# A change to a kernel

A Trainium2 kernel in Tile for eight cores. Each change is traced through the code before it is run; then its result is given, and at the end why.

## The inputs

From the reference program:

~~~python
kernel_name = 'mk_seq_preln_d2_jaxref_r4_616591'
~~~

The reference program's inputs, by name, type and shape, before any split over the cores:

~~~text
L0_attn_x: bfloat16 [4, 512, 1024]
L0_ffn_W_base: bfloat16 [1024, 1024]
L0_ffn_b_base: bfloat16 [1024]
L0_ffn_W_gate: bfloat16 [8, 1024]
L0_ffn_A: bfloat16 [8, 16, 1024]
L0_ffn_B: bfloat16 [8, 1024, 16]
L1_attn_wq_a: bfloat16 [256, 1024]
L1_attn_q_a_ln_w: bfloat16 [256]
L1_attn_wq_b: bfloat16 [4096, 256]
L1_attn_wkv_a: bfloat16 [128, 1024]
L1_attn_kv_a_ln_w: bfloat16 [64]
L1_attn_wkv_b: bfloat16 [6144, 64]
L1_attn_wo: bfloat16 [1024, 4096]
L1_ffn_W: bfloat16 [1024, 1024]
L1_ffn_b: bfloat16 [1024]
L1_ffn_A: bfloat16 [8, 16, 1024]
L1_ffn_B: bfloat16 [8, 1024, 16]
L1_ffn_router_W: bfloat16 [8, 1024]
L1_ffn_router_b: bfloat16 [8]
~~~

## The kernel

This version passes the check below.

~~~python
import contextlib
import math
import ml_dtypes
import numpy as np
import concourse.bass as bass
from concourse import mybir
from concourse.libnrt import PhysicalAddress
from concourse.replica_groups import get_dma_mask_from_physical, logical_to_physical_core_id
BF = mybir.dt.bfloat16
FH = mybir.dt.float16
F32 = mybir.dt.float32
I32 = mybir.dt.int32
ACT = mybir.ActivationFunctionType
ALU = mybir.AluOpType
AX = mybir.AxisListType
C4 = 11
GROUP = [list(range(8))]
SM_SCALE = 128 ** -0.5 * (0.1 * math.log(128.0) + 1.0) ** 2
W8 = ("core_a", "core_b", "hbm")
def input_shard_spec():
    return {
        "L0_ffn_W_base": (W8, None),
        "L0_ffn_W_gate": (None, W8),
        "L0_ffn_A": (None, None, W8),
        "L0_ffn_B": (None, W8, None),
        "L1_attn_wq_a": (None, W8),
        "L1_attn_wkv_a": (None, W8),
        "L1_attn_wq_b": (W8, None),
        "L1_attn_wkv_b": (W8, None),
        "L1_attn_wo": (None, W8),
        "L1_ffn_W": (W8, None),
        "L1_ffn_A": (None, None, W8),
        "L1_ffn_B": (None, W8, None),
        "L1_ffn_router_W": (None, W8),
    }
def _rope_tables():
    dim, base, factor = 64, 10000.0, 128.0
    def corr(r):
        return dim * math.log(2048 / (r * 2 * math.pi)) / (2 * math.log(base))
    low = max(math.floor(corr(32.0)), 0)
    high = min(math.ceil(corr(1.0)), dim - 1)
    hi = high + 0.001 if low == high else float(high)
    ramp = np.clip((np.arange(dim // 2, dtype=np.float32) - low) / (hi - low), 0.0, 1.0)
    keep = 1.0 - ramp
    extra = 1.0 / base ** (np.arange(0, dim, 2, dtype=np.float32) / dim)
    inv = extra / factor * (1.0 - keep) + extra * keep
    fr = np.outer(np.arange(512, dtype=np.float32), inv)
    emb = np.concatenate([fr, fr], -1)
    return np.cos(emb).astype(np.float32), np.sin(emb).astype(np.float32)
def _tables():
    p = np.arange(128)
    pairs = [(n, m) for n in range(4) for m in range(n, 4)]
    selg = np.zeros((128, 10, 64), np.float32)
    for k, (n, m) in enumerate(pairs):
        for lh in range(2):
            for c in {n * 4 + m, m * 4 + n}:
                selg[lh * 64:(lh + 1) * 64, k, lh * 32 + c] = 1.0
    perm = np.zeros((64, 64), np.float32)
    for j in range(32):
        perm[2 * j, j] = 1.0
        perm[2 * j + 1, j + 32] = 1.0
    rot = np.concatenate([-perm[:, 32:], perm[:, :32]], 1)
    pm = np.zeros((128, 192), np.float32)
    pm[:64, :64] = np.eye(64)
    pm[64:, 64:128] = perm
    pm[64:, 128:] = rot
    cb = np.concatenate([np.eye(128), pm, selg.reshape(128, 640)], 1).astype(ml_dtypes.bfloat16)
    m64 = np.zeros((128, 4, 16), np.float32)
    par = np.zeros((128, 128), np.float32)
    for i in range(128):
        h, q = i // 16, i % 16
        m64[i, h // 2, q] = 1.0
        par[i, (h % 2) * 64:(h % 2) * 64 + 64] = 1.0
    selr = np.zeros((128, 16), np.float32)
    selr[p, p % 16] = 1.0
    ch = np.concatenate([np.eye(128), m64.reshape(128, 64), par, selr], 1).astype(np.float16)
    pair = np.zeros((128, 128), np.float32)
    pair[p, p % 64] = 0.5
    pair[p, p % 64 + 64] = 0.5
    i2 = np.zeros((128, 2), np.float32)
    i2[:2] = np.eye(2)
    cf = np.concatenate([pair, i2], 1).astype(np.float32)
    cos, sin = _rope_tables()
    pf = np.zeros((8, 128, 386), np.float32)
    mk = np.zeros((8, 128, 128), np.float32)
    q = p % 16
    for r in range(8):
        pos = np.tile(8 * np.arange(64) + r, 2)
        pf[r, :64, 0:128] = 1.0
        pf[r, 64:, 0:128] = cos[pos].T
        pf[r, :64, 128:256] = sin[pos].T
        pf[r, 64:, 128:256] = sin[pos].T
        pf[r, :, 256:320] = cos[pos]
        pf[r, :, 320:384] = sin[pos]
        inr = ((pos >= 179) & (pos < 511)).astype(np.float32)
        for n2 in range(2):
            pf[r, n2 * 64:(n2 + 1) * 64, 384 + n2] = inr[:64]
        for rk in range(8):
            for ck in range(16):
                bad = (ck > q) | ((ck == q) & (rk > r))
                mk[r, :, rk * 16 + ck] = np.where(bad, 1e30, 0.0)
    return cb, ch, cf, pf, mk.astype(ml_dtypes.bfloat16)
def kernel(tc, ins, outs):
    nc = tc.nc
    out = outs[0]
    pid = nc.partition_id()
    cb_np, ch_np, cf_np, pf_np, mk_np = _tables()
    cb_d, ch_d, cf_d = nc.inline_tensor(cb_np, "tab_cb"), nc.inline_tensor(ch_np, "tab_ch"), nc.inline_tensor(cf_np, "tab_cf")
    pf_d, mk_d = nc.inline_tensor(pf_np, "tab_pf"), nc.inline_tensor(mk_np, "tab_mk")
    V, S, G, T = nc.vector, nc.scalar, nc.gpsimd, nc.tensor
    def bc(ap, shape):
        return ap.to_broadcast(shape)
    with tc.sbuf_pool(name="keep", bufs=1) as kp, tc.psum_pool(name="ps", bufs=2) as ps, \
            tc.sbuf_pool(name="wk", bufs=2) as wk:
        def ps_s():
            return ps.tile([128, 512], F32, name="s", tag="s", bufs=3)
        def ps_a(shape, dt):
            return ps.tile(shape, dt, name="a", tag="a")
        def ps_o(shape, dt=F32):
            return ps.tile(shape, dt, name="o", tag="o", bufs=1)
        def ps_f(shape, dt=F32):
            return ps.tile(shape, dt, name="f", tag="f", bufs=2)
        def c4(dt, cols, name):
            return wk.tile([128, cols], dt, name=name, tag="c4", bufs=C4)
        gr = kp.tile([128, 1024], FH, name="gr")
        w0 = kp.tile([128, 8, 1288], BF, name="w0")
        qa = kp.tile([128, 8, 448], BF, name="qa")
        wq = kp.tile([128, 8, 2, 768], FH, name="wq")
        wov = kp.tile([128, 8, 2, 1024], FH, name="wov")
        w1 = kp.tile([128, 8, 1288], BF, name="w1")
        kall = kp.tile([128, 2, 8, 128], FH, name="kall")
        rall = kp.tile([2, 2, 8, 8], F32, name="rall")
        e16 = kp.tile([128, 8192], BF, name="e16")
        won = e16[:, 0:4096].rearrange("p (b v) -> p b v", b=8)
        woT = e16[:, 4096:8192].rearrange("p (h d) -> p h d", h=4)
        yall = [e16[:].rearrange("p (r d) -> p r d", r=8),
                wq[:].rearrange("p r a f -> p (r a f)")[:, 0:8192].bitcast(BF).rearrange("p (r d) -> p r d", r=8)]
        kp2 = [gr[:].rearrange("p (a k) -> p a k", a=8), w0[:].rearrange("p r f -> p (r f)")[:, 4096:5120].bitcast(FH).rearrange("p (a k) -> p a k", a=8)]
        oT = w0[:].rearrange("p r f -> p (r f)")[:, 0:4096].bitcast(FH).rearrange("p (t h k) -> p t h k", t=2, h=16)
        cb = kp.tile([128, 960], BF, name="cb")
        ch = kp.tile([128, 336], FH, name="ch")
        cf = kp.tile([128, 130], F32, name="cf")
        pf = kp.tile([128, 386], F32, name="pf")
        mk = kp.tile([128, 128], BF, name="mk")
        x = kp.tile([128, 2, 1024], F32, name="x")
        idb, pmx, selg = cb[:, 0:128], cb[:, 128:320], cb[:, 320:960].rearrange("p (k c) -> p k c", k=10)
        idh, m64, par = ch[:, 0:128], ch[:, 128:192], ch[:, 192:320]
        selr, pairm, id2 = ch[:, 320:336], cf[:, 0:128], cf[0:2, 128:130]
        cosq, sinq, cosk, sink = pf[:, 0:128], pf[:, 128:256], pf[:, 256:320], pf[:, 320:384]
        def rsqrt(dst, src, eps, k):
            q_ = wk.tile([128, 4, 4], F32, name="rsq", bufs=6)
            v, y, a, z = (q_[:, j, 0:k] for j in range(4))
            V.tensor_scalar(v, src, eps, 256.0, op0=ALU.add, op1=ALU.mult)
            V.tensor_scalar(y.bitcast(I32), v.bitcast(I32), -0.5, 1597463007.0, op0=ALU.mult, op1=ALU.add)
            for src_, dst_, cst in ((y, z, 3.0), (z, dst, 12.0)):
                if k == 1:
                    V.scalar_tensor_tensor(a, v, src_, src_, op0=ALU.mult, op1=ALU.mult)
                else:
                    V.tensor_tensor(a, v, src_, op=ALU.mult)
                    V.tensor_tensor(a, a, src_, op=ALU.mult)
                V.scalar_tensor_tensor(dst_, a, cst, src_, op0=ALU.subtract, op1=ALU.mult)
        with tc.collective(replica_groups=GROUP, sems=14,
                           shared_outs=[t[:] for t in (gr, w0, qa, wq, wov, w1, kall, rall, e16)]) as cc:
            sems = list(cc.sems)
            def bcast(k, dst, src, pat):
                inc = cc.remote_dma_broadcast_einops(dst, src, remote_sem=sems[k], repeat=pat)
                cc.wait_inc(sems[k], inc, acquire=[dst])
            xA = c4(BF, 2048, "xA")[:].rearrange("p (n l) -> p n l", n=4)
            xB = c4(BF, 2048, "xB")[:].rearrange("p (t l) -> p t l", t=2)
            xv = ins["L0_attn_x"].rearrange("b (c r) l -> r c b l", r=8)[bass.ds(pid, 1)].rearrange("o c b l -> (o c) b l")
            for lh in range(2):
                (nc.sync, nc.scalar)[lh].dma_start(out=xA[lh * 64:(lh + 1) * 64], in_=xv[:, :, lh * 512:(lh + 1) * 512])
            warm = kp.tile([1, 1], F32, name="warm")
            G.memset(warm[:], 0.0)
            S.activation(warm[:], warm[:], ACT.Exp)
            nc.sync.dma_start(out=cf[:], in_=cf_d[:, :])
            nc.sync.dma_start(out=cb[:], in_=cb_d[:, :])
            nc.sync.dma_start(out=ch[:], in_=ch_d[:, :])
            n0 = c4(BF, 1664, "n0")
            n1 = c4(BF, 1536, "n1")
            n2_ = c4(BF, 2048, "n2")
            W0n, A0n, B0n, qan, kan = n0[:, 0:1024], n0[:, 1024:1152], n0[:, 1152:1280], n0[:, 1280:1536], n0[:, 1536:1664]
            W1n, A1n, B1n, gn = n1[:, 0:1024], n1[:, 1024:1152], n1[:, 1152:1280], n1[0:8, 1280:1536]
            qbn, qrhs, wvn = n2_[:, 0:1024], n2_[:, 1024:1792], n2_[:, 1792:2048]
            qan, gn = qan.rearrange("p (b d) -> p b d", b=2), gn.rearrange("p (b d) -> p b d", b=2)
            qbn, qrhs, wvn = qbn.rearrange("p (h d) -> p h d", h=4), qrhs.rearrange("p (h d) -> p h d", h=4), wvn.rearrange("p (h d) -> p h d", h=4)
            nc.sync.dma_start(out=W0n, in_=ins["L0_ffn_W_base"][:, :])
            nc.sync.dma_start(out=A0n, in_=ins["L0_ffn_A"].rearrange("e r d -> (e r) d"))
            nc.sync.dma_start(out=gn[:, 0], in_=ins["L0_ffn_W_gate"][:, :])
            nc.sync.dma_start(out=gn[:, 1], in_=ins["L1_ffn_router_W"][:, :])
            xvt = xv.rearrange("c (t n) l -> c n t l", n=2)
            for k in range(2):
                nc.sync.dma_start(out=xB[k * 64:(k + 1) * 64], in_=xvt[:, k])
            G.memset(qrhs, 0.0)
            wkvb = ins["L1_attn_wkv_b"].rearrange("(h p) d -> p h d", p=192)
            nc.sync.dma_start(out=qrhs[0:64, :, 0:64], in_=wkvb[0:64])
            nc.sync.dma_start(out=wvn, in_=wkvb[64:192])
            qw16 = kp.tile([128, 2], BF, name="qw16")
            nc.sync.dma_start(out=qw16[:], in_=ins["L1_attn_q_a_ln_w"].rearrange("(b p) -> p b", p=128))
            nc.sync.dma_start(out=won, in_=ins["L1_attn_wo"].rearrange("(b p) v -> p b v", p=128))
            bia = kp.tile([1, 2, 1024], BF, name="bia")
            nc.sync.dma_start(out=bia[:, 0], in_=ins["L0_ffn_b_base"][:].unsqueeze(0))
            nc.sync.dma_start(out=bia[:, 1], in_=ins["L1_ffn_b"][:].unsqueeze(0))
            nc.sync.dma_start(out=pf[:], in_=pf_d[bass.ds(pid, 1)].rearrange("o p f -> (o p) f"))
            nc.sync.dma_start(out=mk[:], in_=mk_d[bass.ds(pid, 1)].rearrange("o p f -> (o p) f"))
            kw16 = kp.tile([128, 64], BF, name="kw16")
            nc.sync.dma_start(out=kw16[:], in_=ins["L1_attn_kv_a_ln_w"][:].unsqueeze(0).to_broadcast([128, 64]))
            rb16 = kp.tile([2, 8], BF, name="rb16")
            nc.sync.dma_start(out=rb16[:], in_=ins["L1_ffn_router_b"][:].unsqueeze(0).to_broadcast([2, 8]))
            nc.sync.dma_start(out=W1n, in_=ins["L1_ffn_W"][:, :])
            nc.sync.dma_start(out=A1n, in_=ins["L1_ffn_A"].rearrange("e r d -> (e r) d"))
            nc.sync.dma_start(out=B1n.rearrange("p (e r) -> p e r", e=8), in_=ins["L1_ffn_B"].rearrange("e o r -> o e r"))
            rb8 = kp.tile([2, 8], F32, name="rb8")
            G.tensor_scalar(rb8[:], rb16[:], 0.125, None, op0=ALU.mult)
            win = kp.tile([128, 2], FH, name="win")
            G.tensor_copy(win[:], pf[:, 384:386])
            for h in range(4):
                G.tensor_copy(qrhs[64:128, h, 64:192], pmx[64:128, 64:192])
            ones = kp.tile([1, 128], BF, name="ones")
            G.memset(ones[:], 1.0)
            lhz = kall[:].rearrange("p t r k -> p (t r k)")[:, 0:512]
            V.memset(lhz, 0.0)
            def keep_warm(n, src):
                pz = ps_s()
                for _ in range(n):
                    T.matmul(pz[:], src[:, 0:128], src, start=True, stop=True, skip_group_check=True)
            keep_warm(12, lhz)
            ET = mybir.EngineType
            whole = contextlib.ExitStack()
            whole.enter_context(tc.manual_schedule(engines={ET.Pool}))
            early = contextlib.ExitStack()
            early.enter_context(tc.manual_schedule(engines={ET.PE}))
            st = wk.tile([128, 4, 6], F32, name="st", bufs=1)
            mv = wk.tile([128, 4, 2], F32, name="mv", bufs=1)
            me = wk.tile([128, 4, 2], F32, name="me", bufs=1)
            jk = wk.tile([128, 512], FH, name="jk", tag="pp", bufs=4)
            for n in (2, 3):
                S.activation(jk[:], xA[:, n], ACT.Identity, scale=1.0 / 512, accum_out=me[:, n, 0:1])
                S.activation(jk[:], xA[:, n], ACT.Square, scale=512.0 ** -0.5, accum_out=me[:, n, 1:2])
            nc.scalar.dma_start(out=B0n.rearrange("p (e r) -> p e r", e=8), in_=ins["L0_ffn_B"].rearrange("e o r -> o e r"))
            nc.scalar.dma_start(out=qan, in_=ins["L1_attn_wq_a"].rearrange("(b p) d -> p b d", p=128))
            nc.scalar.dma_start(out=kan, in_=ins["L1_attn_wkv_a"][:, :])
            nc.scalar.dma_start(out=qbn, in_=ins["L1_attn_wq_b"].rearrange("(h p) d -> p h d", p=128))
            for n in range(2):
                V.bn_stats(st[:, n], xA[:, n])
                V.bn_aggr(mv[:, n], st[:, n])
            V.tensor_copy(me[:, 0:2, 0], mv[:, 0:2, 0])
            V.tensor_tensor(me[:, 0:2, 1], mv[:, 0:2, 0], mv[:, 0:2, 0], op=ALU.mult)
            V.tensor_tensor(me[:, 0:2, 1], me[:, 0:2, 1], mv[:, 0:2, 1], op=ALU.add)
            pst = ps_o([128, 8])
            T.matmul(pst[:], pairm, me[:].rearrange("p n k -> p (n k)"), start=True, stop=True)
            keep_warm(7, cb[:, 320:832])
            mr = wk.tile([128, 4, 2], F32, name="mr", bufs=1)
            V.tensor_copy(mr[:], pst[:].rearrange("p (n k) -> p n k", k=2))
            m2 = wk.tile([128, 4], F32, name="m2", bufs=1)
            V.tensor_tensor(m2[:], mr[:, :, 0], mr[:, :, 0], op=ALU.mult)
            V.tensor_tensor(m2[:], mr[:, :, 1], m2[:], op=ALU.subtract)
            rsqrt(mr[:, :, 1], m2[:], 1e-5, 4)
            V.scalar_tensor_tensor(m2[:], mr[:, :, 0], -1.0, mr[:, :, 1], op0=ALU.mult, op1=ALU.mult)
            hA = c4(FH, 2048, "hA")[:].rearrange("p (n l) -> p n l", n=4)
            psg = ps_o([64, 512])
            prods = []
            for n in range(3, -1, -1):
                w = 4 - n
                if n < 2:
                    S.activation(hA[:, n], xA[:, n], ACT.Identity, scale=mr[:, n, 1:2], bias=m2[:, n:n + 1])
                else:
                    V.tensor_scalar(hA[:, n], xA[:, n], mr[:, n, 0:1], mr[:, n, 1:2], op0=ALU.subtract, op1=ALU.mult)
                prod = c4(FH, 2048, "prod")[:].rearrange("p (j l) -> p j l", j=4)
                for j0 in range(0, w, 2):
                    j1 = min(j0 + 2, w) if n == 0 else w
                    if j0 < 2 or n == 0:
                        (G if n == 3 else V).tensor_tensor(prod[:, j0:j1], bc(hA[:, n:n + 1], [128, j1 - j0, 512]), hA[:, n + j0:n + j1], op=ALU.mult)
                base = sum(4 - j for j in range(n))
                prods.append([(selg[:, base + j], prod[:, j]) for j in range(w)])
            early.close()
            early.enter_context(tc.manual_schedule(engines={ET.PE, ET.DVE, ET.Activation}))
            mms = prods[1] + prods[2] + prods[0] + prods[3]
            for k, (sel_, prod_) in enumerate(mms):
                T.matmul(psg[:], sel_, prod_, start=(k == 0), stop=(k == 9))
            gs = wk.tile([128, 1024], FH, name="gs", tag="pp", bufs=4)
            for lh in range(2):
                S.activation(gs[0:16, lh * 512:(lh + 1) * 512], psg[lh * 32:lh * 32 + 16], ACT.Copy, scale=512.0 ** -0.5)
            bcast(0, gr[:], gs[0:16, :], "R p f -> S (R p) f")
            hT = c4(FH, 2048, "hT")[:].rearrange("p (a j n c) -> p a j n c", a=2, j=4, n=4)
            for j in range(4):
                pt = ps_a([128, 4, 2, 64], FH)
                for n in range(4):
                    T.transpose(pt[:, n].rearrange("p a c -> p (a c)"), hA[:, n, j * 128:(j + 1) * 128], idh)
                S.copy(hT[:, :, j].rearrange("p a n c -> p n a c"), pt[:])
            s1 = c4(BF, 1288, "s1")
            pt = ps_a([128, 1024], BF)
            for b in range(8):
                T.transpose(pt[:, b * 128:(b + 1) * 128], W0n[:, b * 128:(b + 1) * 128], idb)
            S.copy(s1[:, 0:1024], pt[:])
            pt = ps_a([128, 1024], BF)
            T.transpose(pt[:, 0:128], B0n, idb)
            T.transpose(pt[:, 128:256], A0n, idb)
            T.transpose(pt[:, 256:264], gn[:, 0], idb[0:8, 0:8])
            T.transpose(pt[:, 264:272], gn[:, 1], idb[0:8, 0:8])
            V.tensor_copy(s1[:, 1024:1288], pt[:, 0:264])
            bcast(1, w0[:], s1[:, 0:1288], "R p f -> S p R f")
            s5 = c4(BF, 1288, "s5")
            V.tensor_copy(s5[:, 1280:1288], pt[:, 264:272])
            s2 = c4(BF, 448, "s2")
            pt = ps_a([128, 1024], BF)
            for b in range(2):
                T.transpose(pt[:, b * 128:(b + 1) * 128], qan[:, b], idb)
            S.copy(s2[:, 0:256], pt[:, 0:256])
            pk = ps_a([128, 192], F32)
            T.matmul(pk[:], kan, pmx, start=True, stop=True)
            V.tensor_copy(s2[:, 256:448], pk[:])
            bcast(2, qa[:], s2[:], "R p f -> S p R f")
            qw = kp.tile([128, 2], F32, name="qw")
            V.tensor_scalar(qw[:], qw16[:], -SM_SCALE, None, op0=ALU.mult)
            def prep_wq():
                s3 = c4(FH, 1536, "s3")[:].rearrange("p (a f) -> p a f", a=2)
                for lb in range(2):
                    pq, pr_ = ps_s(), ps_a([128, 256], F32)
                    for h in range(4):
                        lw = qbn[:, h, lb * 128:(lb + 1) * 128]
                        T.matmul(pq[:, h * 128:(h + 1) * 128], lw, qrhs[:, h, 0:128], start=True, stop=True)
                        T.matmul(pr_[:, h * 64:64 + h * 64], lw, qrhs[:, h, 128:192], start=True, stop=True)
                    S.activation(s3[:, lb, 0:512], pq[:], ACT.Copy, scale=qw[:, lb:lb + 1])
                    S.activation(s3[:, lb, 512:768], pr_[:], ACT.Copy, scale=qw[:, lb:lb + 1])
                bcast(3, wq[:], s3, "R p a f -> S p R a f")
            s4_, WT = [], {}
            def prep_wov_t(h, copy=True):
                pt = WT[h] = (ps_f if h < 2 else ps_a)([128, 1024], BF)
                for b in range(8):
                    T.transpose(pt[:, b * 128:(b + 1) * 128], won[:, b, h * 128:(h + 1) * 128], idb)
                if copy:
                    prep_wov_c(h)
            def prep_wov_c(h):
                S.copy(woT[:, h], WT[h][:])
            def prep_wov_m(pr, *halves):
                if pr == 0:
                    s4_.append(c4(FH, 2048, "s4")[:].rearrange("p (a f) -> p a f", a=2))
                for half in halves:
                    po = ps_f([128, 512])
                    for hh in range(2):
                        T.matmul(po[hh * 64:(hh + 1) * 64, :], wvn[:, pr * 2 + hh],
                                 woT[:, pr * 2 + hh, half * 512:(half + 1) * 512], start=True, stop=True)
                    S.copy(s4_[0][:, pr, half * 512:(half + 1) * 512], po[:])
            def prep_w1():
                pt = ps_a([128, 1024], BF)
                for b in range(8):
                    T.transpose(pt[:, b * 128:(b + 1) * 128], W1n[:, b * 128:(b + 1) * 128], idb)
                S.copy(s5[:, 0:1024], pt[:])
                pt = ps_a([128, 1024], BF)
                T.transpose(pt[:, 0:128], B1n, idb)
                T.transpose(pt[:, 128:256], A1n, idb)
                V.tensor_copy(s5[:, 1024:1280], pt[:, 0:256])
            pg = ps_o([128, 8, 16])
            for b in range(8):
                T.matmul(pg[:, b], gr[:, b * 128:(b + 1) * 128], selr, start=True, stop=True)
            gv = pg[:].rearrange("p b (m n) -> p b n m", m=4)
            mx = wk.tile([128, 8, 4], F32, name="mx", bufs=1)
            V.tensor_reduce(mx[:], gv, axis=AX.X, op=ALU.max)
            e = wk.tile([128, 2, 8, 16], F32, name="e", bufs=1)
            em = lambda k: e[:, k].rearrange("p b (m n) -> p b m n", m=4)
            en = lambda k: e[:, k].rearrange("p b (m n) -> p b n m", m=4)
            V.tensor_tensor(em(0), pg[:].rearrange("p b (m n) -> p b m n", m=4), bc(mx[:].unsqueeze(2), [128, 8, 4, 4]), op=ALU.subtract)
            S.activation(e[:, 0], e[:, 0], ACT.Exp)
            prep_wq()
            se = wk.tile([128, 8, 4], F32, name="se", bufs=1)
            V.tensor_reduce(se[:], en(0), axis=AX.X, op=ALU.add)
            V.reciprocal(se[:], se[:])
            V.tensor_tensor(em(1), em(0), bc(se[:].unsqueeze(2), [128, 8, 4, 4]), op=ALU.mult)
            V.tensor_scalar(e[:, 1, :, 0:16:5], e[:, 1, :, 0:16:5], 1.0, None, op0=ALU.add)
            P2 = wk.tile([128, 8, 16, 2], FH, name="P2", bufs=1)
            for d in range(2):
                V.tensor_copy(P2[:, :, :, d], e[:, 1])
            prep_wov_t(0)
            prep_wov_t(1)
            hTv = hT.rearrange("p a j n c -> p (a j) n c")
            st0 = [wk.tile([128, 2, 6], F32, name="lnst", bufs=4) for _ in range(2)]
            PM = []
            for b in range(8):
                if b % 4 == 0:
                    PM.append([ps_s() if b == 0 else ps_f([128, 512]) for t in range(2)])
                    for t in range(2):
                        T.matmul(PM[-1][t][:], idb, xB[:, t, b * 128:b * 128 + 512], start=True, stop=False, skip_group_check=True)
                bb, pm_ = b % 4, PM[b // 4]
                tmp = wk.tile([128, 1024], FH, name="tmp", tag="pp", bufs=4)
                (G if b == 3 else V).tensor_tensor(tmp[:].rearrange("p (m n c d) -> p (m n) c d", m=4, n=4, d=2).rearrange("p (m n) c d -> p m n (c d)", m=4).rearrange("p m n (c d) -> p m n c d", d=2),
                                bc(P2[:, b].rearrange("p (m n) d -> p m n d", m=4).unsqueeze(3), [128, 4, 4, 32, 2]),
                                bc(hTv[:, b].unsqueeze(2), [128, 4, 4, 64]).rearrange("p m n (c d) -> p m n c d", d=2), op=ALU.mult)
                tv = tmp[:].rearrange("p (m t k) -> p m t k", m=4, t=2)
                for t in range(2):
                    for m in range(4):
                        T.matmul(pm_[t][:, bb * 128:(bb + 1) * 128], tv[:, m, t], idh, start=False, stop=(m == 3), skip_group_check=True)
            def msg_out(t, b2):
                V.bn_stats(st0[t][:, b2], PM[b2][t][:])
                S.copy(x[:, t, b2 * 512:(b2 + 1) * 512], PM[b2][t][:])
            prep_wov_t(2, False)
            prep_wov_t(3, False)
            keep_warm(7, cb[:, 320:832])
            msg_out(0, 0)
            prep_wov_c(2)
            msg_out(0, 1)
            prep_wov_c(3)
            def norm_stats(ts, s_):
                k_ = len(ts)
                mv_ = wk.tile([128, 4, 2], F32, name="lnmv", bufs=4)
                for j, t in enumerate(ts):
                    V.bn_aggr(mv_[:, j * 2:j * 2 + 2, 0], s_[t][:])
                rsqrt(mv_[:, 0:k_, 1], mv_[:, 1:k_ * 2:2, 0], 1e-5, k_)
                V.scalar_tensor_tensor(mv_[:, 2:2 + k_, 1], mv_[:, 0:k_ * 2:2, 0], -1.0, mv_[:, 0:k_, 1], op0=ALU.mult, op1=ALU.mult)
                return [(mv_[:, j * 2:j * 2 + 1, 0], mv_[:, j:j + 1, 1], mv_[:, 2 + j:3 + j, 1]) for j in range(k_)]
            def norm_apply(t, sc):
                lt = c4(FH, 2048, "lnh")
                S.activation(lt[:, 640:1024], x[:, t, 640:1024], ACT.Identity, scale=sc[1], bias=sc[2])
                V.tensor_scalar(lt[:, 0:640], x[:, t, 0:640], sc[0], sc[1], op0=ALU.subtract, op1=ALU.mult)
                return lt
            def transpose_h(h_, hT_):
                p0, p1 = ps_a([128, 5, 128], FH), ps_a([128, 3, 128], FH)
                for b_ in range(8):
                    T.transpose(p0[:, b_] if b_ < 5 else p1[:, b_ - 5], h_[:, b_ * 128:(b_ + 1) * 128], idh)
                V.tensor_copy(hT_[:, 0:5], p0[:])
                S.copy(hT_[:, 5:8], p1[:])
            def layer_norm_b(lt):
                h_, hT_ = lt[:, 0:1024], lt[:, 1024:2048].rearrange("p (b k) -> p b k", b=8)
                transpose_h(h_, hT_)
                return hT_
            st_ = {}
            def ffn0_gate(t, h1):
                pl = ps_o([128, 136])
                for b in range(8):
                    T.matmul(pl[:], h1[:, b], w0[:, b, 1152:1288], start=(b == 0), stop=(b == 7))
                st_[t] = [pl]
            def ffn0_route(t):
                pl, = st_[t]
                lg = wk.tile([128, 4, 8], F32, name="lg", bufs=4)
                lg0, m8, ge, rw = (lg[:, j] for j in range(4))
                V.tensor_copy(lg0, pl[:, 128:136])
                V.max(m8, lg0)
                V.tensor_scalar(ge, lg0, m8[:, 1:2], None, op0=ALU.is_ge)
                V.tensor_scalar(lg0, lg0, m8[:, 0:1], None, op0=ALU.subtract)
                S.activation(lg0, lg0, ACT.Exp)
                V.tensor_tensor(rw, lg0, ge, op=ALU.mult)
                sm = wk.tile([128, 1], F32, name="sm", bufs=4)
                V.tensor_reduce(sm[:], rw, axis=AX.X, op=ALU.add)
                V.reciprocal(sm[:], sm[:])
                V.tensor_scalar(rw, rw, sm[:], None, op0=ALU.mult)
                tw = wk.tile([128, 2, 128], FH, name="tw")
                V.tensor_tensor(tw[:, 0].rearrange("p (e r) -> p e r", e=8), pl[:, 0:128].rearrange("p (e r) -> p e r", e=8),
                                bc(rw.unsqueeze(2), [128, 8, 16]), op=ALU.mult)
                st_[t] = [tw]
            F0 = {}
            def ffn0_base(t, half, b0, b1, h1):
                if b0 == 0:
                    F0[t, half] = ps_s()
                    T.matmul(F0[t, half][:], ones[:], bia[:, 0, half * 512:(half + 1) * 512], start=True, stop=False)
                for b in range(b0, b1):
                    T.matmul(F0[t, half][:], h1[:, b], w0[:, half * 4:half * 4 + 4, b * 128:(b + 1) * 128], start=False, stop=False)
            def ffn0_mix(t):
                tw, = st_[t]
                pt = ps_a([128, 128], FH)
                T.transpose(pt[:], tw[:, 0], idh)
                S.copy(tw[:, 1], pt[:])
            def ffn0_lora(t, half):
                T.matmul(F0[t, half][:], st_[t][0][:, 1], w0[:, half * 4:half * 4 + 4, 1024:1152], start=False, stop=True)
            def ffn0_out(t, half):
                hs = slice(half * 512, (half + 1) * 512)
                V.tensor_tensor(x[:, t, hs], F0[t, half][:], x[:, t, hs], op=ALU.add)
                V.bn_stats(st1[t][:, half], x[:, t, hs])
            def lat_mm(h2):
                pl = ps_f([128, 448])
                for b in range(8):
                    T.matmul(pl[:], h2[:, b], qa[:, b], start=(b == 0), stop=(b == 7))
                return pl
            def lat_a(t, pl):
                k1 = wk.tile([128, 2, 64], F32, name="k1", bufs=1)
                V.tensor_tensor(k1[:, 0], pl[:, 320:384], cosk, op=ALU.mult)
                V.tensor_tensor(k1[:, 1], pl[:, 384:448], sink, op=ALU.mult)
                ss = wk.tile([128, 4], F32, name="ss")
                sj = wk.tile([128, 256], FH, name="sj", bufs=1)
                S.activation(sj[:, 0:64], pl[:, 256:320], ACT.Square, scale=1.0 / 8, accum_out=ss[:, 0:1])
                S.activation(sj[:], pl[:, 0:256], ACT.Square, scale=1.0 / 16, accum_out=ss[:, 1:2])
                nat = wk.tile([128, 384], FH, name="nat", bufs=1)
                V.tensor_tensor(nat[:, 64:128], k1[:, 0], k1[:, 1], op=ALU.add)
                rsqrt(ss[:, 2:4], ss[:, 0:2], 1e-6, 2)
                V.scalar_tensor_tensor(nat[:, 0:64], pl[:, 256:320], ss[:, 2:3], kw16[:], op0=ALU.mult, op1=ALU.mult)
                S.activation(nat[:, 128:384], pl[:, 0:256], ACT.Copy, scale=ss[:, 3:4])
                st_[2 + t] = nat
            LK = {}
            def send_keys(t):
                bcast(6 + t, kall[:, t], LK[t][:, 0], "R p f -> S p R f")
            def lat_b(t):
                nat = st_[2 + t]
                lat = wk.tile([128, 3, 128], FH, name="lat")
                pk_, pt = ps_o([128, 128], FH), ps_a([128, 2, 128], FH)
                T.transpose(pk_[:], nat[:, 0:128], idh)
                V.tensor_copy(lat[:, 0], pk_[:])
                LK[t] = lat
                if t == 0:
                    send_keys(0)
                for j in range(2):
                    T.transpose(pt[:, j], nat[:, (j + 1) * 128:(j + 2) * 128], idh)
                S.copy(lat[:, 1:3], pt[:])
                return lat[:, 1:3]
            def queries(t, hg, ql):
                qt = c4(FH, 2048, "qt")
                q = qt[:, 0:1024].rearrange("p (a h q) -> p h a q", a=8, h=8)
                t2 = qt[:, 1024:1536]
                v = lambda ap, n: ap.rearrange("p (h a q) -> p h a q", h=n, a=8)
                b4 = lambda ap, n: bc(ap.rearrange("p (a q) -> p a q", a=8).unsqueeze(1), [128, n, 8, 16])
                hold = {}
                def main_pe(rr):
                    pq = hold[rr] = ps_f([128, 512])
                    for h in range(4):
                        for lb in range(2):
                            T.matmul(pq[:, h * 128:(h + 1) * 128], wq[:, hg * 2 + rr, lb, h * 128:(h + 1) * 128], ql[:, lb], start=(lb == 0), stop=(lb == 1))
                def main_v(rr):
                    V.tensor_tensor(q[:, rr * 4:rr * 4 + 4], v(hold[rr][:], 4), b4(cosq, 4), op=ALU.mult)
                def rot_pe():
                    pq = hold[2] = ps_f([128, 512])
                    for k in range(4):
                        for lb in range(2):
                            T.matmul(pq[:, k * 128:(k + 1) * 128], wq[:, hg * 2 + k // 2, lb, 512 + k % 2 * 128:640 + k % 2 * 128], ql[:, lb], start=(lb == 0), stop=(lb == 1))
                def rot_v():
                    V.tensor_tensor(v(t2, 4), v(hold[2][:], 4), b4(sinq, 4), op=ALU.mult)
                def add(rr):
                    for k in range(2):
                        dst = q[64:128, rr * 4 + k:rr * 4 + 4:2]
                        (G if k else V).tensor_tensor(dst, dst, v(t2[k * 64:(k + 1) * 64, rr * 256:(rr + 1) * 256], 2), op=ALU.add)
                chunks = [[lambda: rot_pe()],
                          [lambda: main_pe(0), lambda: rot_v()],
                          [lambda: main_pe(1), lambda: main_v(0), lambda: add(0)],
                          [lambda: main_v(1), lambda: add(1)]]
                return qt[:, 0:1024].rearrange("p (a k) -> p a k", a=8), chunks
            def values_zero():
                ve = c4(FH, 1536, "veo")[:].rearrange("p (a f) -> p a f", a=8)
                G.memset(ve[:, :, 0:64], 0.0)
                G.memset(ve[:, :, 128:192], 0.0)
                return ve
            def keys(t):
                V.tensor_copy(kp2[t].rearrange("p a (r c) -> p a r c", r=8), kall[:, t].rearrange("p r (a c) -> p a r c", a=8))
            def values(t, ve):
                pv_ = ps_a([128, 8, 64], FH)
                for a in range(8):
                    T.transpose(pv_[:, a], kp2[t][0:64, a], idh[0:64, 0:64])
                V.tensor_copy(ve[:, :, 64:128], pv_[:])
                return ve
            class Unit:
                pass
            blocks = [(t, hg) for t in range(2) for hg in range(4)]
            units = []
            for t, hg in blocks:
                for i in range(4):
                    for n in range(2):
                        u = Unit()
                        u.t, u.hg, u.i, u.n, u.w, u.k = t, hg, i, n, 128 * (i + 1), len(units)
                        units.append(u)
            def st_S(u):
                u.s = ps_s()
                T.matmul(u.s[:, 0:u.w], Q[u.t, u.hg][:, u.n * 4 + u.i], kp2[u.t][:, u.n * 4:u.n * 4 + u.i + 1].rearrange("p a k -> p (a k)"),
                         start=True, stop=False, skip_group_check=True)
                T.matmul(u.s[:, u.w - 128:u.w], idb, mk[:], start=False, stop=True, skip_group_check=True)
            def st_M(u):
                u.mn = wk.tile([128, 1], F32, name="mn", bufs=4)
                V.tensor_reduce(u.mn[:], u.s[:, 0:u.w], axis=AX.X, op=ALU.min)
            def st_E(u):
                if u.i == 0 and u.n == 0:
                    RS[u.t, u.hg] = wk.tile([128, 2, 4], F32, name="rs", bufs=3)
                u.pp = wk.tile([128, 2, 512], FH, name="pp", tag="pp", bufs=4)
                S.activation(u.pp[:, 0, 0:u.w], u.s[:, 0:u.w], ACT.Exp, scale=-1.0, bias=u.mn[:], accum_out=RS[u.t, u.hg][:, u.n, u.i:u.i + 1])
            def st_X(u):
                u.pt = ps_a([128, 4, 128], FH)
                for j in range(u.i + 1):
                    T.transpose(u.pt[:, j], u.pp[:, 0, j * 128:(j + 1) * 128], idh)
            def st_C(u):
                (V.tensor_copy if u.k % 4 == 3 else S.copy)(u.pp[:, 1, 0:u.w], u.pt[:, 0:u.i + 1].rearrange("p j k -> p (j k)"))
            def st_O(u):
                if u.i == 0 and u.n == 0:
                    PO[u.t, u.hg] = ps_o([128, 2, 4, 4, 16])
                po = PO[u.t, u.hg]
                pe = u.pp[:, 1].rearrange("p (j h e q) -> p j e h q", j=4, e=2, q=16)
                for j in range(u.i + 1):
                    T.matmul(po[:, u.n, u.i], VE[u.t][:, u.n * 4 + j, 64:192], pe[:, j, 0], start=(j == 0), stop=False, skip_group_check=True)
                    T.matmul(po[:, u.n, u.i], VE[u.t][:, u.n * 4 + j, 0:128], pe[:, j, 1], start=False, stop=(j == u.i), skip_group_check=True)
            def finish(t, hg, last=False):
                rs, hold = RS[t, hg], {}
                def a():
                    nb = hold["nb"] = c4(FH, 2048, "nb")
                    V.reciprocal(rs[:], rs[:])
                    G.tensor_tensor(nb[:, 0:512].rearrange("p (a k) -> p a k", a=8), bc(m64.unsqueeze(1), [128, 8, 64]),
                                    bc(rs[:].rearrange("p n i -> p (n i)").unsqueeze(2), [128, 8, 64]), op=ALU.mult)
                    S.copy(nb[:, 1024:2048].bitcast(F32), PO[t, hg][:].rearrange("p n i h q -> p (n i h q)"))
                def b():
                    pn = hold["pn"] = ps_a([128, 512], F32)
                    T.matmul(pn[:], par, hold["nb"][:, 0:512], start=True, stop=True)
                def c():
                    V.tensor_tensor(oT[:, t, hg * 4:hg * 4 + 4].rearrange("p h (a q) -> p a h q", a=8),
                                    hold["nb"][:, 1024:2048].bitcast(F32).rearrange("p (a h q) -> p a h q", a=8, h=4),
                                    hold["pn"][:].rearrange("p (a h q) -> p a h q", a=8, h=4), op=ALU.mult)
                def a_last():
                    nb = hold["nb"] = c4(FH, 2048, "nb")
                    V.reciprocal(rs[:], rs[:])
                    V.tensor_tensor(nb[:, 0:512].rearrange("p (a k) -> p a k", a=8), bc(m64.unsqueeze(1), [128, 8, 64]),
                                    bc(rs[:].rearrange("p n i -> p (n i)").unsqueeze(2), [128, 8, 64]), op=ALU.mult)
                def b_last():
                    b()
                    S.copy(hold["nb"][:, 1024:2048].bitcast(F32), hold["pn"][:])
                def c_last():
                    V.tensor_tensor(oT[:, t, hg * 4:hg * 4 + 4].rearrange("p h (a q) -> p a h q", a=8),
                                    PO[t, hg][:].rearrange("p n i h q -> p (n i) h q"),
                                    hold["nb"][:, 1024:2048].bitcast(F32).rearrange("p (a h q) -> p a h q", a=8, h=4), op=ALU.mult)
                return (a_last, b_last, c_last) if last else (a, b, c)
            PW = {}
            def project(t, p0, p1):
                for half in range(2):
                    hs = slice(half * 512, (half + 1) * 512)
                    if p0 == 0:
                        PW[t, half] = ps_f([128, 512])
                    pw = PW[t, half]
                    for g in range(p0, p1, 4):
                        for pr in range(g, g + 4):
                            T.matmul(pw[:], oT[:, t, pr], wov[:, pr // 2, pr % 2, hs], start=(pr == 0), stop=(pr == 15))
                        yield
                    if p1 == 16:
                        if half == 0:
                            PW[t, "st"] = wk.tile([128, 2, 6], F32, name="lnst", bufs=4)
                        V.tensor_tensor(x[:, t, hs], pw[:], x[:, t, hs], op=ALU.add)
                        V.bn_stats(PW[t, "st"][:, half], x[:, t, hs])
                        yield
            F = {}
            def ffn1_norm(t):
                lt = norm_apply(t, norm_stats((0,), [PW[t, "st"]])[0])
                h_, h3 = lt[:, 0:1024], lt[:, 1024:2048].rearrange("p (b k) -> p b k", b=8)
                F[t] = {"h": h_, "h3": h3}
            def ffn1_router(t, between=lambda: None):
                h_ = F[t]["h"]
                pq = ps_a([128, 8, 2], F32)
                for b in range(8):
                    T.matmul(pq[:, b], h_[:, b * 128:(b + 1) * 128], win[:], start=True, stop=True)
                qm = wk.tile([128, 8, 2], BF, name="qm", bufs=2)
                qm2 = wk.tile([128, 8, 2], BF, name="qm2", bufs=2)
                V.tensor_copy(qm[:], pq[:])
                V.tensor_tensor(qm2[:], pq[:], qm[:], op=ALU.subtract)
                between()
                keep_warm(1, cb[:, 320:832])
                pr_ = ps_a([2, 8], F32)
                for k_, q_ in enumerate((qm, qm2)):
                    for b in range(8):
                        T.matmul(pr_[:], q_[:, b], w1[:, b, 1280:1288], start=(k_ == 0 and b == 0), stop=(k_ == 1 and b == 7))
                rsd = wk.tile([2, 8], F32, name="rsd")
                V.scalar_tensor_tensor(rsd[:], pr_[:], -1.0 / 332, rb8[:], op0=ALU.mult, op1=ALU.subtract)
                F[t]["rsd"] = rsd
            def ffn1_send(t):
                bcast(8 + t, rall[:, t], F[t]["rsd"][:], "R p f -> S p R f")
            def ffn1_transpose(t):
                h_, h3 = F[t]["h"], F[t]["h3"]
                transpose_h(h_, h3)
            def ffn1_lowrank(t):
                ptt = ps_a([128, 128], F32)
                for b in range(8):
                    T.matmul(ptt[:], w1[:, b, 1152:1280], F[t]["h3"][:, b], start=(b == 0), stop=(b == 7))
                tS = F[t]["tS"] = wk.tile([128, 128], F32, name="tS", bufs=2)
                S.copy(tS[:], ptt[:])
            def ffn1_base(t, half, tile_=None, b0=0, b1=8):
                if b0 == 0:
                    F[t][half] = tile_
                    T.matmul(tile_[:], ones[:], bia[:, 1, half * 512:(half + 1) * 512], start=True, stop=False)
                o_ = F[t][half]
                for b in range(b0, b1):
                    T.matmul(o_[:], F[t]["h3"][:, b], w1[:, half * 4:half * 4 + 4, b * 128:(b + 1) * 128], start=False, stop=False)
            def ffn1_route(t):
                rl = wk.tile([2, 12], F32, name="rl")
                V.tensor_reduce(rl[:, 0:8], rall[:, t].rearrange("p r e -> p e r"), axis=AX.X, op=ALU.add)
                V.tensor_reduce(rl[:, 8:9], rl[:, 0:8], axis=AX.X, op=ALU.min)
                S.activation(rl[:, 0:8], rl[:, 0:8], ACT.Exp, scale=-1.0, bias=rl[:, 8:9], accum_out=rl[:, 9:10])
                V.reciprocal(rl[:, 9:10], rl[:, 9:10])
                rx = wk.tile([2, 8, 16], F32, name="rx")
                V.tensor_scalar(rx[:], bc(rl[:, 0:8].unsqueeze(2), [2, 8, 16]), rl[:, 9:10], 2.0, op0=ALU.mult, op1=ALU.mult)
                prw = ps_a([128, 2], F32)
                T.matmul(prw[:], rx[:].rearrange("p e r -> p (e r)"), id2, start=True, stop=True)
                tT = F[t]["tT"] = wk.tile([128, 2, 64], FH, name="tT")
                V.tensor_tensor(tT[:], F[t]["tS"][:].rearrange("p (n c) -> p n c", n=2), bc(prw[:].unsqueeze(2), [128, 2, 64]), op=ALU.mult)
            def ffn1_lora(t, half):
                T.matmul(F[t][half][:], F[t]["tT"][:].rearrange("p n c -> p (n c)"), w1[:, half * 4:half * 4 + 4, 1024:1152], start=False, stop=True)
            def ffn1_out(t, half):
                F[t]["y"] = yall[t][:, 0]
                hs = slice(half * 512, (half + 1) * 512)
                if t == 0 and half == 0:
                    yc = c4(F32, 512, "yc")[:]
                    S.copy(yc, F[t][half][:])
                    G.tensor_tensor(F[t]["y"][:, hs], yc, x[:, t, hs], op=ALU.add)
                    return
                V.tensor_tensor(F[t]["y"][:, hs], F[t][half][:], x[:, t, hs], op=ALU.add)
            ov = out.rearrange("(t n) (c r) d -> t n c r d", n=2, r=8)
            def send(k, t, y, hs):
                for arm in tc.SwitchCoreId([mybir.EngineType.Pool], n=128):
                    rank = arm.logical % 8
                    phys = [logical_to_physical_core_id(arm.logical - rank + r, arm.node_id_4) for r in range(8)]
                    masks = [get_dma_mask_from_physical(p_, phys[0]) for p_ in phys]
                    dst = PhysicalAddress.from_phys(phys[0], node_id=arm.node_id_4)
                    if rank == 0:
                        cc.wait_inc(sems[k], sum(m.bit_count() for m in masks[1:]), acquire=[yall[t][:, 1:8, hs]])
                    else:
                        cc.remote_dma(yall[t][:, rank, hs], y[:, hs], remote_sem=sems[k], pid=dst.pnc, routing_id=dst.rid, dma_engine_mask=masks[rank])
            def store(t, half):
                hs = slice(half * 512, (half + 1) * 512)
                send(10 + t * 2 + half, t, F[t]["y"], hs)
                with tc.If(pid == 0):
                    for n in range(2):
                        nc.sync.dma_start(out=ov[t, n, :, :, hs], in_=yall[t][n * 64:(n + 1) * 64, :, hs])
            early.close()
            st1 = [wk.tile([128, 2, 6], F32, name="lnst", bufs=4) for _ in range(2)]
            Q, VE, PO, RS = {}, {}, {}, {}
            ql = []
            with tc.manual_schedule(engines={ET.PE, ET.DVE, ET.Activation}):
                ha = norm_apply(0, norm_stats((0,), st0)[0])
                msg_out(1, 0)
                h1 = [layer_norm_b(ha)]
                keep_warm(1, cb[:, 320:832])
                msg_out(1, 1)
                ffn0_gate(0, h1[0])
                ffn0_route(0)
                ffn0_base(0, 0, 0, 8, h1[0])
                ffn0_mix(0)
                hb = norm_apply(1, norm_stats((1,), st0)[0])
                ffn0_base(0, 1, 0, 2, h1[0])
                ffn0_lora(0, 0)
                ffn0_out(0, 0)
                ffn0_base(0, 1, 2, 8, h1[0])
                ffn0_lora(0, 1)
                h1.append(layer_norm_b(hb))
                ffn0_out(0, 1)
                ffn0_gate(1, h1[1])
                prep_wov_m(0, 0, 1)
                prep_wov_m(1, 0)
                ha = norm_apply(0, norm_stats((0,), st1)[0])
                prep_wov_m(1, 1)
                ffn0_base(1, 0, 0, 8, h1[1])
                h2 = layer_norm_b(ha)
                pl0 = lat_mm(h2)
                ffn0_route(1)
                ffn0_base(1, 1, 0, 8, h1[1])
                lat_a(0, pl0)
                ffn0_mix(1)
                ve0 = values_zero()
                ql.append(lat_b(0))
                bcast(4, wov[:], s4_[0], "R p a f -> S p R a f")
                ffn0_lora(1, 0)
                ffn0_lora(1, 1)
                Q[0, 0], ch_ = queries(0, 0, ql[0])
                ch_[0][0]()
                ffn0_out(1, 0)
                for c_ in ch_[1:]:
                    for f in c_:
                        f()
                keys(0)
            with contextlib.nullcontext():
                work = {k: [] for k in range(-2, 80)}
                for b, (t, hg) in enumerate(blocks[1:]):
                    nxt, ch_ = None, None
                    def start(t=t, hg=hg, b=b):
                        Q[t, hg], ch2 = queries(t, hg, ql[t])
                        for j, c_ in enumerate(ch2):
                            work[b * 8 + 2 + j] += c_
                    work[b * 8 + 1].append(start)
                def second():
                    lt = norm_apply(1, norm_stats((1,), st1)[0])
                    yield
                    hT_ = layer_norm_b(lt)
                    yield
                    lat_a(1, lat_mm(hT_))
                    yield
                    yield
                    ql.append(lat_b(1))
                    for _ in range(3):
                        yield
                    send_keys(1)
                gen2 = second()
                for k in range(1, 18, 2):
                    work[k].append(lambda: next(gen2, None))
                work[-2].append(lambda: VE.__setitem__(0, values(0, ve0)))
                work[-1].append(lambda: ffn0_out(1, 1))
                work[4].append(prep_w1)
                work[12].append(lambda: bcast(5, w1[:], s5[:, 0:1288], "R p f -> S p R f"))
                work[23].append(lambda: (keys(1), VE.__setitem__(1, values(1, values_zero()))))
                def chain():
                    yield from project(0, 0, 16)
                    ffn1_norm(0)
                    yield
                    yield
                    ffn1_router(0)
                    yield
                    ffn1_transpose(0)
                    yield
                    ffn1_lowrank(0)
                    yield
                    yield
                    ffn1_send(0)
                    for _ in range(6):
                        yield
                    ffn1_route(0)
                    yield
                    while True:
                        if step[0] < 57:
                            yield
                        else:
                            break
                    yield from project(1, 0, 12)
                step = [0]
                gen = chain()
                for k in range(34, 64):
                    work[k].append(lambda: next(gen, None))
                hand = contextlib.ExitStack()
                hand.enter_context(tc.manual_schedule(engines={ET.PE, ET.DVE, ET.Activation}))
                for k in range(-2, 64):
                    if k == 2:
                        hand.close()
                        hand2 = contextlib.ExitStack()
                        hand2.enter_context(tc.manual_schedule(engines={ET.Activation}))
                    if k == 63:
                        hand2.close()
                    step[0] = k
                    if 0 <= k + 2 < 64:
                        st_S(units[k + 2])
                        st_M(units[k + 2])
                    if 0 <= k + 1 < 64:
                        st_E(units[k + 1])
                    if 0 <= k < 64:
                        st_X(units[k])
                        st_C(units[k])
                    if 0 <= k - 1 < 64:
                        st_O(units[k - 1])
                        if (k - 1) % 8 == 7:
                            a, b, c = finish(*blocks[(k - 1) // 8])
                            a()
                            work[k + 1].append(b)
                            work[k + 2].append(c)
                    for f in work.get(k, []):
                        f()
                step[0] = 64
                for _ in gen:
                    pass
                a, b, c = finish(*blocks[7], last=True)
                a()
                b()
                st_O(units[63])
            with tc.manual_schedule(engines={ET.PE, ET.DVE, ET.Activation}):
                ffn1_base(0, 0, ps_s(), 0, 3)
                c()
                for _ in project(1, 12, 16):
                    pass
                ffn1_base(0, 0, None, 3, 8)
                ffn1_lora(0, 0)
                ffn1_out(0, 0)
                store(0, 0)
                ffn1_base(0, 1, ps_s())
                ffn1_lora(0, 1)
                ffn1_norm(1)
                ffn1_router(1, lambda: ffn1_transpose(1))
                ffn1_send(1)
                ffn1_out(0, 1)
                store(0, 1)
                ffn1_base(1, 0, ps_f([128, 512]), 0, 2)
                ffn1_lowrank(1)
                ffn1_base(1, 0, None, 2, 6)
                ffn1_route(1)
                ffn1_base(1, 0, None, 6, 8)
                ffn1_base(1, 1, ps_f([128, 512]), 0, 1)
                ffn1_lora(1, 0)
                ffn1_out(1, 0)
                store(1, 0)
                ffn1_base(1, 1, None, 1, 8)
                ffn1_lora(1, 1)
                ffn1_out(1, 1)
                store(1, 1)
            whole.close()
~~~

## The check

Each version is built for the chip and then run in the instruction-level simulator with its race detector on. The run must end, and the outputs must be finite and agree with the reference within bounds. A version can fail by a data race, a semaphore race, a deadlock, NaN or inf, wrong values, a read of memory that it has not written, or a refusal by the build. The simulator fills memory that was never written with NaN and refuses most reads of bytes that still belong to an earlier tile. Tile gives a tile its slot at its first write; tiles of one tag take their slots in the order in which the code first writes them, while other ready work may be reordered; a deadlock over slots is found when the kernel is built.

## Change 1, to the kernel above

~~~diff
--- before.py
+++ after.py
@@ -490,7 +490,7 @@
             def lat_b(t):
                 nat = st_[2 + t]
                 lat = wk.tile([128, 3, 128], FH, name="lat")
-                pk_, pt = ps_o([128, 128], FH), ps_a([128, 2, 128], FH)
+                pk_, pt = (ps_o if t == 0 else ps_a)([128, 128], FH), ps_a([128, 2, 128], FH)
                 T.transpose(pk_[:], nat[:, 0:128], idh)
                 V.tensor_copy(lat[:, 0], pk_[:])
                 LK[t] = lat
@@ -814,7 +814,7 @@
                     if k == 2:
                         hand.close()
                         hand2 = contextlib.ExitStack()
-                        hand2.enter_context(tc.manual_schedule(engines={ET.Activation}))
+                        hand2.enter_context(tc.manual_schedule(engines={ET.DVE, ET.Activation}))
                     if k == 63:
                         hand2.close()
                     step[0] = k
~~~

### Trace

1. Hunk one: in `lat_b`, `pk_` comes from tag "o" (`ps_o`, 1 slot) when t == 0 and from tag "a" (`ps_a`, 2 slots) when t == 1. Shape [128, 128] FH stays, and `pt` stays in "a". Hunk two: from k = 2 to the close at k = 63, DVE joins Activation in the hand-written order. PE stays free there; Pool was already in hand order through `whole`.

2. Operand and space check. `pk_` is 256 bytes per partition, inside one bank. The tags take 3 + 2 + 1 + 2 = 8 banks before and after. Per the Trainium skill's PSUM page, a transpose writes its input dtype and VectorE may read any dtype there, so the fp16 `T.transpose(pk_[:], nat[:, 0:128], idh)` and its DVE copy remain legal.

3. Where does `lat_b(1)` run? `gen2` advances on odd k: norm at 1, `layer_norm_b` at 3, `lat_a` at 5, nothing at 7, `lat_b(1)` at 9, `send_keys(1)` at 15. At k = 9, `st_O(units[8])` has just first written `PO[0, 1]`, whose last reader is `a()` at k = 16. With the single "o" slot, an in-order DVE would have stood at `V.tensor_copy(lat[:, 0], pk_[:])` behind work it must do itself. Tag "a" takes that tile off `PO`'s slot.

4. Does "a" have room at k = 9? `work[9]` holds `start`, then `gen2`, then `b` (appended at step 8). `u.pt` of unit 9 is read by `st_C` earlier in the step. `pk_` takes one slot and `pt` the other; `pk_` is read by DVE and `pt` by ACT. Then `pn` is allocated by `b`, and `work[10]` begins with `c`, since it was appended at step 8 before the query chunk. Unit 10's `u.pt` uses the other slot meanwhile. The count never needs a third slot.

5. Other "a" users under ordered DVE: can `p0`, `p1` of `transpose_h` meet a live `pn`? `pn` lives at steps 8b+9 and 8b+10. `transpose_h` runs at 3 and 47, `prep_w1` at 4, `values` at 23, the router at 46, `lowrank` at 48, `ffn1_route` at 56. None lies in a `pn` window, so the pairs fit.

6. Tag "f", 2 slots. Queries: `hold[2]` at 8b+2, `hold[0]` at 8b+3 just before `rot_v`, `hold[1]` at 8b+4 before `main_v(0)`. For b = 4, `PW[0, 0]` also lives over 34 to 38, so at k = 35 both slots are full when `main_pe(0)` comes. Is that a cycle? `rot_v` needs only `hold[2]` and `sinq`, and the next DVE operation needing `hold[0]` is `main_v(0)` at k = 36. DVE can run `rot_v`, free the slot, and release PE. The same holds at k = 36.

7. Remaining "f" trips. At k = 5, `lat_mm` is queued ahead of the query chunk, with `hold[1]` live: two tiles. `PW[0, 1]` is read at 43, ahead of that step's `main_pe(0)`. `PW[1, 0]` and `PW[1, 1]` start at 57 and 60, while the last queries (b = 6) end at k = 53. No blockage.

8. Tags "s", "pp" and "o". Step k writes scores for k+2 and reads those for k+1, so two of 3 "s" slots; the one `keep_warm` at 46 takes the third. `u.pp` spans k+1 to k-1, three of 4. `PO` is copied out by `a()` at 8b+8, ahead of the next block's first write at 8b+9. Every release lies behind in DVE order.

9. Non-PSUM waits. `c4` at k = 2 to 9 holds about n1, s5, s4, ve0, two `qt`, one `lnh` and `nb`, under 11. Tag `lat` needs two of its default 2 slots. `nat` has 1 slot, and `nat(0)` was consumed in `lat_b(0)`.

10. Can ordered DVE stall on another core? `keys(1)` at 23 needs the broadcast issued at 15, fed by the copy at 9. `ffn1_route` at 56 needs the send at 50, fed by `rsd` at 46. The DVE work and the arrivals that each core's sends depend on all come earlier, so no cross-core cycle forms.

11. Overlaid storage: `kp2[1]` and `oT` lie in `w0`, written from k = 10 on; the last `w0` matmuls come before the loop. Ordering DVE adds constraint and removes no wait.

12. The riskiest access is the new `pk_` in "a" beside `pt` and `pn` at k = 9; it closes because `c` stands first in `work[10]` and both tiles are drained before. No cycle or unordered access was found; the forecast is a pass.

Verdict before the run: it passes the check (chance of passing: 86 in 100).

### Result

The version passed the check.

## Why change 1 passed

A near version deadlocked:

~~~text
concourse.bass_interp.DeadlockException: Deadlock detected!
Tile o_1099 (needed by I-1101, InstMatmult from kernel.py::494) is waiting for a slot of tag 'o' (without tag= or offset=, a tile's tag is its name) of pool 'ps' (bufs=1); all of that tag's slots are held by o_1094.
Tile f_1174 (needed by I-1175, InstMatmult from kernel.py::514) is waiting for a slot of tag 'f' (without tag= or offset=, a tile's tag is its name) of pool 'ps' (bufs=2); all of that tag's slots are held by f_1122, f_1146.
[cut]
~~~

From that version to this one:

~~~diff
--- before.py
+++ after.py
@@ -491,5 +491,5 @@
                 nat = st_[2 + t]
                 lat = wk.tile([128, 3, 128], FH, name="lat")
-                pk_, pt = ps_o([128, 128], FH), ps_a([128, 2, 128], FH)
+                pk_, pt = (ps_o if t == 0 else ps_a)([128, 128], FH), ps_a([128, 2, 128], FH)
                 T.transpose(pk_[:], nat[:, 0:128], idh)
                 V.tensor_copy(lat[:, 0], pk_[:])
~~~

The risky place is step 9 of the loop. There `st_O(units[8])` first writes `PO[0, 1]` into the only "o" slot, and `lat_b(1)` runs after it. That slot is released by `S.copy(...PO[t, hg]...)` in `a()` at step 16, which needs the block's remaining units. Their scores pass through `st_M`, a DVE reduction.

With `ET.DVE` in `manual_schedule`, DVE follows the code order, so `V.tensor_copy(lat[:, 0], pk_[:])` comes before the `st_M` of units 12 to 15. With `pk_` in "o", its transpose waits for `PO[0, 1]`, the copy waits for the transpose, and the later reductions wait behind the copy. The near version, which differs only in this `pk_` line, reports exactly that: o_1099 waits for tag 'o', held by o_1094, likely `PO[0, 1]`. The 'f' wait is likely the knock-on: `main_pe` lacks a slot because `rot_v` and `main_v` stand behind the same copy.

`(ps_o if t == 0 else ps_a)` moves the second tile to tag "a", whose other tiles are drained within a step or two. At t == 0 "o" is still free of `PO`. In the kernel before the change the same "o" line was protected by DVE being free to run the later reductions first. The deciding rule is slot release plus manual engine order, from the code and the message.

On a chip. No chip run of this version is shown, and a pass in the simulator leaves that open.

The trace in hindsight. Step 3 decided it: it placed `PO[0, 1]` and `lat_b(1)` both at k = 9, with the release at k = 16, and named an in-order DVE standing behind its own later work. The near version's message confirms that cycle. Steps 4 and 5 gave the other half, that "a" never needs a third slot, and the pass settles that as well as the "f" question of step 6.

Step 8 is false in "Every release lies behind in DVE order": `PO` is released by `S.copy` and `u.s` by `S.activation`, both on ACT, so those releases lie in ACT's order. The slots still suffice. Step 9's "about" list of `c4` tiles is a loose count; no missing tile was found, and the pass shows no block on that tag.

To carry over. When an engine is put into hand-written order, check each tile in a one-slot tag: its read on that engine must not come before work on the same engine that the slot's present holder still needs in order to be released.
